# A change to a kernel

A Trainium2 kernel in raw Bass. Each change is traced through the code before it is run; then its result is given, and at the end why.

## The inputs

The reference program's inputs, by name, type and shape:

~~~text
L0_attn_x: float32 [2, 2048, 256]
L0_attn_W_in: float32 [256, 1024]
L0_attn_conv_w: float32 [4, 1, 512]
L0_attn_conv_b: float32 [512]
L0_attn_W_x: float32 [512, 96]
L0_attn_W_dt: float32 [64, 512]
L0_attn_b_dt: float32 [512]
L0_attn_A_log: float32 [512, 16]
L0_attn_D: float32 [512]
L0_attn_W_out: float32 [512, 256]
L0_ffn_gate_w: float32 [15, 256]
L0_ffn_fc1_w: float32 [15, 512, 256]
L0_ffn_fc1_b: float32 [15, 512]
L0_ffn_geglu_mult: float32 [15, 256]
L0_ffn_fc2_w: float32 [15, 256, 256]
L0_ffn_fc2_b: float32 [15, 256]
L0_ffn_s_fc1_w: float32 [1024, 256]
L0_ffn_s_fc1_b: float32 [1024]
L0_ffn_s_geglu_mult: float32 [512]
L0_ffn_s_fc2_w: float32 [256, 512]
L0_ffn_s_fc2_b: float32 [256]
~~~

## The kernel

This version passes the check below. Parts that the changes do not touch are left out, as marked.

~~~python
import concourse.bass as bass
from concourse import mybir
from contextlib import ExitStack
def mamba_moe_block(nc, x, w_in, conv_w, conv_b, w_x, w_dt, b_dt, a_log, d_skip, w_out, gate_w,
                    packs, fc2_b, ident_in, tri_in, prio_in, restart_in, tiles_in, rows_in, out):
    fp32 = mybir.dt.float32
    u32 = mybir.dt.uint32
    ALU = mybir.AluOpType
    ACT = mybir.ActivationFunctionType
    AX = mybir.AxisListType
    P = 128
    B, L, DM = x.shape
    KM = DM // P
    ND = w_out.shape[1]
    DIN = ND * P
# ... lines 16 to 20 left out
    TC = 512
    NT = TC // P
    CPB = L // TC
    NC = B * CPB
    TT = NC * NT
    E = gate_w.shape[2]
    TOPK = 3
    NF = 2
    F = NF * P
    W1, B1, W2, MU = 0, KM * 2 * F, KM * 2 * F + 2 * NF, KM * 2 * F + 2 * NF + NF * DM
    PACK = MU + NF
    ST = 256
    NST = ST // P
    NS = 2
    NG = N // NS
    DAR = 4
    SLOT_TILES = (TOPK * B * L + E * (ST - 1)) // ST
    TILES_IN = tiles_in.shape[1]
    MAXT = B * L // ST
    assert packs.shape[2] == PACK and packs.shape[0] == E + 2 and NC % 2 == 0
    assert SLOT_TILES <= TILES_IN
    xf = x.rearrange("b (t p) d -> p (b t) d", p=P)
    xc = x.rearrange("b (c t p) d -> (b c) p t d", p=P, t=NT)
    outc = out.rearrange("b (c t p) d -> (b c) p t d", p=P, t=NT)
    def dram(name, shape):
        return nc.dram_tensor(name, shape, fp32, kind="Internal").ap()
    bc_dram = dram("bc_rows", [2, 2, N, TC])
    xnT_dram = dram("xn_transposed", [NC, P, KM * TC])
# ... lines 49 to 54 stand in the diff
    xsl = x_slots.rearrange("(g t p) d -> g p t d", p=P, t=NST)
    yr = y_rows[TRASH:TRASH + TOPK * B * L, :].rearrange("(k c t p) d -> k c p t d", k=TOPK, t=NT, p=P)
    ctx = ExitStack()
    with ctx:
        def sb(name, shape, dt=fp32):
            return ctx.enter_context(nc.sbuf_tensor(name, shape, dt))
        def pb(name):
            return ctx.enter_context(nc.psum_tensor(name, [P, 512], fp32))
        def sem(name):
            return ctx.enter_context(nc.semaphore(name))
        ident = sb("ident", [P, P])
        tiles = sb("tiles", [P, TILES_IN])
        rows_of = sb("rows_of", [P, NC * TOPK * NT + 2 * NST])
        win = sb("win", [P, KM, 2 * DIN])
        wx = sb("wx", [P, ND, XD])
        wdt = sb("wdt", [R, DIN])
        wout = sb("wout", [P, ND, DM])
        gw = sb("gw", [P, KM, E])
        cw = sb("cw", [P, ND, TAPS])
        cb = sb("cb", [P, ND])
        bdt = sb("bdt", [P, ND])
        al = sb("al", [P, ND * N])
        am = sb("am", [P, ND * N])
# ... lines 78 to 84 stand in the diff
                             for i in range(4))
        U = [U0, U1]
        gy = [region[:, i * TOPK * NT * DM:(i + 1) * TOPK * NT * DM].rearrange("p (k d) -> p k d", d=DM)
              for i in range(2)]
        scanbuf = sb("scanbuf", [P, 12 * NS * TC])
        tables = [scanbuf[:, i * TT * E:(i + 1) * TT * E] for i in range(14)]
        lgT = [scanbuf[0:E, (14 + i) * TC:(15 + i) * TC] for i in range(2)]
        def group(i):
            return scanbuf[:, i * NS * TC:(i + 1) * NS * TC].rearrange("p (n t) -> p n t", n=NS)
        h = [group(i) for i in range(3)]
        hC = [group(3 + i) for i in range(3)]
        dA = [group(6 + i) for i in range(DAR)]
        se = [group(10)[:, i, :] for i in range(2)]
        sw = [group(11)[:, i, :] for i in range(2)]
        spreadbuf = sb("spreadbuf", [P, 4 * NS * TC])
        Bb = [spreadbuf[:, i * NS * TC:(i + 1) * NS * TC].rearrange("p (n t) -> p n t", n=NS) for i in (0, 1)]
        Cb = [spreadbuf[:, i * NS * TC:(i + 1) * NS * TC].rearrange("p (n t) -> p n t", n=NS) for i in (2, 3)]
        sresT = sb("sresT", [P, NT, 2 * P])
        gT = sb("gT", [P, 2, NT, P])
        early, early2 = sresT[:, :, :].rearrange("p t d -> p (t d)"), gT[:, :, :, :].rearrange("p i t d -> p (i t d)")
        tri, ones = early[:, 0:P], early[:, P:2 * P]
        st = early[:, 2 * P:2 * P + TT * 6]
        lo = 2 * P + TT * 6
        mean, var, dev, rstd, ra, rb = (early[:, lo + i * TT:lo + (i + 1) * TT] for i in range(6))
        top = early[:, lo + 6 * TT:lo + 9 * TT].rearrange("p (k t) -> p k t", k=TOPK)
        prio, restart = early2[:, 0:TT * E], early2[:, TT * E:2 * TT * E]
        big = scanbuf[:, 8 * NS * TC:8 * NS * TC + TILES_IN * E]
        xn_early = [group(8 + i) for i in range(2)]
        comb = sb("comb", [P, TT * (E + 1)])
        cnt = sb("cnt", [P, E])
        one_e = sb("one_e", [P, E])
        incl = sb("incl", [P, E])
        base = sb("base", [P, E])
        tef = sb("tef", [P, TILES_IN])
        te = sb("te", [P, TILES_IN], u32)
        slot = sb("slot", [P, NC * TOPK * NT], u32)
        wk = sb("wk", [P, NC * TOPK * NT])
        ix = [sb(f"ix{i}", [P, TOPK * NT], u32) for i in range(4)]
        xa = sb("xa", [P, 2, NT, DM])
        xnT = [sb(f"xnT{i}", [P, KM, TC]) for i in range(2)]
        xnTs = sb("xnTs", [P, KM, TC])
        xr = sb("xr", [P, ND, HALO + TC])
        xdb = sb("xdb", [XD, TC])
        combT = sb("combT", [E + 1, TC])
        state = sb("state", [P, ND * N])
        wp = [sb(f"wp{i}", [P, PACK]) for i in range(2)]
# ... lines 131 to 137 stand in the diff
        def expert(i, n):
            at = 2 * NST * ROW + i * 512
            return moebuf[:, at:at + 512].rearrange("p (n t) -> p n t", n=n)
        xsT, ys, eact = ([expert(2 * k + i, n) for i in range(2)] for k, n in enumerate((KM, NST, NF)))
        iy = [sb(f"iy{i}", [P, NST], u32) for i in range(4)]
        trash = [rows_of[:, NC * TOPK * NT + i * NST:NC * TOPK * NT + (i + 1) * NST] for i in range(2)]
        y = [pb(f"y{i}") for i in range(4)]
        fh = [pb(f"fh{i}") for i in range(3)]
        po = pb("po")
        dBu, yT = y[0:2], y[2:4]
        s_mark = sem("waits_taken")
        s_const0 = sem("routing_constants_loaded")
        s_const = sem("constants_loaded")
        s_am = sem("decay_exponentiated")
        s_init = sem("constants_set")
        s_made = sem("constants_made")
        s_xq = [sem(f"x_quarter_{i}") for i in range(4)]
        s_v = sem("vector_steps")
        s_bn = sem("row_statistics")
        s_var = sem("variance_ready")
        s_sd = sem("deviation_ready")
        s_xn = sem("xn_ready")
        s_T = sem("xn_transposed_psum")
        s_xnT = sem("xnT_copied")
        s_xts = [sem(f"xnT_stored_{i}") for i in range(2)]
        s_xrs = [sem(f"xn_rows_stored_{i}") for i in range(4)]
        s_rt = sem("routing_done")
# ... lines 165 to 171 left out
        s_zf = sem("slots_zeroed")
# ... lines 173 to 202 left out
        s_t1 = sem("softplus_rounding")
        s_t2 = sem("softplus_corrected")
        s_dl = sem("delta_ready")
        s_du = sem("du_ready")
        s_dA = sem("dA_ready")
        s_dBu = sem("dBu_ready")
        s_h = sem("h_ready")
        s_st = sem("state_kept")
        s_hC = sem("hC_ready")
        s_ns = sem("y_accumulated")
        s_yg = sem("y_gated")
        s_mw = [sem(f"expert_fc1_weights_{i}") for i in range(2)]
        s_mv = [sem(f"expert_fc2_weights_{i}") for i in range(2)]
        s_mx = [sem(f"slot_rows_{i}") for i in range(2)]
        s_mw2 = sem("expert_fc2_scaled")
        s_mT = sem("slot_rows_transposed")
        s_mTc = sem("slot_rowsT_copied")
        s_mf1 = sem("expert_gate_half_ready")
        s_mf2 = sem("expert_up_half_ready")
        s_mg = sem("expert_gelu_ready")
        s_ma = sem("expert_product_ready")
        s_m2 = sem("expert_fc2_ready")
        s_my = sem("slot_out_copied")
        s_mys = [sem(f"slot_out_scattered_{i}") for i in range(2)]
        s_row = sem("row_numbers_staged")
        s_iy = sem("output_rows_made")
        s_gy = [sem(f"rows_gathered_{i}") for i in range(2)]
# ... lines 230 to 235 stand in the diff
        VFRONT = 4
        NQ = NC * 2 * 2 * NG
        LEAD = 3
        side = [("inx", 0, j) for j in range(ND)] + [("xp", 0), ("dt", 0, 0), ("dt", 0, 1)]
        for c in range(NC):
            side += [("dt", c, 2)] + [("back", c - 1, 2)] * (c > 0)
            side += [("dt", c, 3)] + [("back", c - 1, 3)] * (c > 0)
            side += [("out", c - 1, 0), ("out", c - 1, 1)] * (c > 0)
            side += [("inx", c + 1, j) for j in range(ND)] * (c < NC - 1)
            side += [("ct", c), ("res", c, 0), ("res", c, 1), ("res", c, 2), ("res", c, 3), ("back", c, 0)]
            side += [("xp", c + 1), ("dt", c + 1, 0)] * (c < NC - 1) + [("back", c, 1)]
            side += [("dt", c + 1, 1)] * (c < NC - 1)
        side += [("back", NC - 1, 2), ("back", NC - 1, 3), ("out", NC - 1, 0), ("out", NC - 1, 1)]
        before = {job: i for i, job in enumerate(side)}
        def after(*job):
            return before[job] + 1
        def at_least(eng, sem, count):
            if count > 0:
                eng.wait_ge(sem, count)
        def place(q):
            return q // 32, q % 32 // 16, q % 16 // 2, q % 32 // 16 * 2 + q % 2, q // 2
        FIRST, PERIOD = 69, 3
        SHARED, SPERIOD = 2, 8
        SCATTER = 8
        gate_bank = (fh[0], fh[1], fh[2], fh[0])
        up_bank = (fh[1], fh[2], fh[0], fh[1])
        out_bank = (fh[2], fh[0])
# ... lines 263 to 265 left out
        def shared_at(s):
            c, step = divmod(s - SHARED, SPERIOD)
            return (c, step) if 0 <= c < NC else (None, None)
# ... lines 269 to 273 left out
        def over_e(r):
            return r.unsqueeze(2).to_broadcast([P, TT, E])
# ... lines 276 to 284 left out
        def _(sp):
# ... lines 286 to 288 left out
            for i in range(4):
                sp.dma_start(xall[:, i * 8 * DM:(i + 1) * 8 * DM].rearrange("p (t d) -> p t d", d=DM),
                             xf[:, i * 8:(i + 1) * 8, :]).then_inc(s_xq[i], 16)
# ... lines 292 to 361 left out
            for s in range(NQ):
# ... lines 363 to 368 left out
                if tile_at(s, -2) is not None:
# ... lines 370 to 372 left out
                elif tile_at(s, -1) is not None:
                    load_fc2(tile_at(s, -1), weights)
                if tile_at(s, 2) is not None and tile_at(s, 2) + 2 < SLOT_TILES:
# ... lines 376 to 379 left out
                turn, step = divmod(s - SHARED, SPERIOD)
                if step == 5 and 2 <= turn < NC - 1:
                    load_shared_xnT(turn + 1)
                if step == 0 and 1 <= turn <= NC:
                    store_shared(turn - 1)
                if step == 2 and 1 <= turn < NC:
# ... lines 386 to 389 left out
                if unit is not None and unit[0] == 0 and unit[1] == TOPK - 1 and unit[3] == 0:
# ... lines 391 to 427 left out
        def _(pe):
# ... lines 429 to 450 left out
            def rank():
                pe.wait_ge(s_init, INIT)
# ... lines 453 to 455 left out
            def shared_in(c, f, half):
                if half == 0:
                    if f < 2:
                        at_least(pe, s_oc, 2 * c)
                        at_least(pe, s_a, ND * c)
                    elif f == 3:
                        pe.wait_ge(s_g, ND * c + 1)
                    bank = gate_bank[f]
                else:
                    if f < 3:
                        pe.wait_ge(s_g, ND * c + f + 2)
                    else:
                        pe.wait_ge(s_a, ND * c + 1)
                    bank = up_bank[f]
                if c >= 2 and half == 0 and f == 0:
                    pe.wait_ge(s_xsh, (c - 1) * 16)
                src = xnT[c] if c < 2 else xnTs
                ft = f % NF + (0 if half else NF)
                for m in range(KM):
                    mm = pe.matmul(bank[:, :], w1[f // NF][:, m, ft * P:(ft + 1) * P], src[:, m, :],
                                   start=(m == 0), stop=(m == KM - 1))
                mm.then_inc(s_f1, 1)
            def shared_out(c, half, t):
                pe.wait_ge(s_a, ND * c + ND)
                tok = (half * 2 + t) * P
                for f in range(ND):
                    mm = pe.matmul(out_bank[half][:, t * DM:(t + 1) * DM], act[:, f, tok:tok + P],
                                   w2[f // NF][:, f % NF, :], start=(f == 0), stop=(f == ND - 1))
                if t == 1:
                    mm.then_inc(s_o, 1)
# ... lines 486 to 495 left out
            def gate_project(c, i):
                enter("res", c, i)
                lo = DIN + i // 2 * 2 * P
                for t in range(2):
                    tok = (i % 2 * 2 + t) * P
                    for m in range(KM):
                        mm = pe.matmul(po[:, t * 2 * P:(t + 1) * 2 * P], xnT[c % 2][:, m, tok:tok + P],
                                       win[:, m, lo:lo + 2 * P], start=(m == 0), stop=(m == KM - 1))
# ... lines 504 to 527 left out
            def out_project(c, half, t):
# ... lines 529 to 531 left out
                rows = po[:, t * DM:(t + 1) * DM]
                pe.matmul(rows, combT[:, tok:tok + P], b2[:, :], start=True, stop=False)
                for d in range(ND):
                    mm = pe.matmul(rows, gated[:, d, tok:tok + P], wout[:, d, :], start=False, stop=(d == ND - 1))
# ... lines 536 to 546 left out
            def expert_in(i, bank, first, done):
                for f in range(NF):
                    ft = first + f
# ... lines 550 to 582 left out
                for i in range(NS):
                    for t in range(NT):
                        mm = pe.matmul(yT[q % 2][:, t * P:(t + 1) * P], hC[q % 3][:, i, t * P:(t + 1) * P],
                                       ident[:, :], is_transpose=True, start=False, stop=False,
                                       skip_group_check=True)
                mm.then_inc(s_ns, 1)
            for c in range(NC):
                turn_xn(c)
                if c >= 1:
                    logits(c - 1)
                if c >= 2:
                    turn_logits(c - 2)
                if c == 2:
                    pe.wait_ge(s_const, NCONST)
                if 2 <= c < 2 + ND:
                    in_project(0, c - 2)
            logits(NC - 1)
            turn_logits(NC - 2)
            turn_logits(NC - 1)
            x_project(0, 0)
            x_project(0, 1)
            step_project(0, 0)
            step_project(0, 1)
            rank()
            pe.wait_ge(s_rkc, 1)
            pe.wait_ge(s_made, 1 + ND)
            pe.wait_ge(s_ws2, 2)
            for s in range(NQ):
# ... lines 611 to 616 stand in the diff
                    step_project(c, 3)
                elif r in (1, 3) and c > 0:
                    turn_back(c - 1, 2 + r // 2)
                elif r in (4, 5, 6, 7) and c > 0:
                    out_project(c - 1, (r - 4) // 2, r % 2)
                elif r in (8, 9, 10, 11) and c + 1 < NC:
                    in_project(c + 1, r - 8)
                elif r == 12:
                    turn_weights(c)
                elif r == 13:
                    gate_project(c, 0)
                elif r == 17:
                    gate_project(c, 2)
                elif r == 19:
                    turn_back(c, 0)
                elif r in (20, 21) and c + 1 < NC:
                    x_project(c + 1, r - 20)
                elif r == 22 and c + 1 < NC:
                    step_project(c + 1, 0)
                elif r == 23:
# ... lines 637 to 651 stand in the diff
                    expert_out(tile_at(s, 4))
                if tile_at(s, 2) is not None:
                    expert_up(tile_at(s, 2))
                if tile_at(s, -1) is not None:
                    turn_rows(tile_at(s, -1))
                if r == 14:
                    gate_project(c, 1)
                elif r == 18:
                    gate_project(c, 3)
            state_sum(NQ - 2)
            state_sum(NQ - 1)
            for s in range(NQ, FIRST + PERIOD * (SLOT_TILES - 1) + 5):
                if tile_at(s, 4) is not None:
                    expert_out(tile_at(s, 4))
                if tile_at(s, 2) is not None:
                    expert_up(tile_at(s, 2))
            turn_back(NC - 1, 2)
            turn_back(NC - 1, 3)
            for half in range(2):
                out_project(NC - 1, half, 0)
                out_project(NC - 1, half, 1)
        @block.scalar
# ... lines 674 to 683 stand in the diff
                    sa.wait_ge(s_lgT, c - 1)
                    sa.wait_ge(s_xts[c % 2], (c // 2 - 1) * 16)
                dst = xnT[c] if c < 2 else xn_early[c % 2]
                for m in range(KM):
                    sa.activation(dst[:, m, :], y[2 * (c % 2) + m][:, :], ACT.Copy).then_inc(s_xnT, 1)
                if c >= 2:
                    sa.wait_ge(s_xnT, (c + 1) * KM)
                    sa.dma_start(xnT_dram[c].rearrange("p (k t) -> p k t", k=KM), dst).then_inc(s_xts[c % 2], 16)
            def copy_logits(c):
                sa.wait_ge(s_lgT, c + 1)
                at_least(sa, s_lgf, c - 1)
                sa.activation(lgT[c % 2], fh[c % 2][0:E, :], ACT.Copy).then_inc(s_lgTc, 1)
            def exp_and_log():
                sa.preload_act_table_set("natural_log_exp_and_others")
            def take_inx(c, j):
                sa.wait_ge(s_sf, after("inx", c, j))
                sa.wait_ge(s_halo, c + 1)
                if c < 2:
                    sa.wait_ge(s_xrs[c], 32)
                    sa.wait_ge(s_T, 2 * c + 2)
                sa.activation(xr[:, j, HALO:], po[:, :], ACT.Copy)
                at_least(sa, s_ns, 32 * (c - 2) + 18)
                at_least(sa, s_du, (c - 1) * ND)
                sa.activation(U[c % 2][:, j, :], po[:, :], ACT.Identity, scale=cw[:, j, HALO:TAPS],
                              bias=cb[:, j:j + 1]).then_inc(s_sv, 1)
            def silu_u(c, j):
                sa.wait_ge(s_tap, c * ND * HALO + (5, 6, 11, 12)[j])
                sa.activation(U[c % 2][:, j, :], U[c % 2][:, j, :], ACT.Silu).then_inc(s_u, 1)
            def silu_gate(c, i):
                sa.wait_ge(s_sf, after("res", c, i))
                at_least(sa, s_yg, 2 * (2 * c + i // 2))
                if c == 0 and i == 0:
                    sa.wait_ge(s_rt, 1)
                half = i % 2
                sa.activation(sresT[:, 2 * half:2 * half + 2, :], po[:, :].rearrange("p (t d) -> p t d", t=2),
# ... lines 719 to 724 stand in the diff
                sa.activation(combT[:, :], po[0:E + 1, :], ACT.Copy).then_inc(s_sv, 1)
            def take_xp(c):
                sa.wait_ge(s_sf, after("xp", c))
                at_least(sa, s_bcd, c * 16)
                sa.activation(xdb[:, :], po[0:XD, :], ACT.Copy).then_inc(s_sv, 1)
            def softplus_split(c, d):
                m = c * ND + d
                sa.wait_ge(s_sf, after("dt", c, d))
                at_least(sa, s_t2, m - 1)
                sa.activation(se[d % 2], po[:, :], ACT.Abs, bias=bdt[:, d:d + 1]).then_inc(s_ab, 1)
                at_least(sa, s_dA, 32 * (c - 1) + 16 * (d // 2) + 14 + d % 2 + 1)
                at_least(sa, s_du, m - ND + 1)
                if c == 0:
                    sa.wait_ge(s_xrs[2], 32)
                sa.activation(delta[:, d, :], po[:, :], ACT.Relu, bias=bdt[:, d:d + 1]).then_inc(s_sv, 1)
            def softplus_exp(c, d):
                sa.wait_ge(s_ab, c * ND + d + 1)
                sa.activation(se[d % 2], se[d % 2], ACT.Exp, scale=-1.0).then_inc(s_ex, 1)
            def softplus_sum(c, d):
                m = c * ND + d
                sa.wait_ge(s_ex, m + 1)
                at_least(sa, s_l, m - 1)
                at_least(sa, s_t1, m - 1)
                sa.activation(sw[d % 2], se[d % 2], ACT.Identity, bias=1.0).then_inc(s_w, 1)
            def softplus_log(c, d):
                sa.wait_ge(s_w, c * ND + d + 1)
                at_least(sa, s_dBu, 2 * (32 * (c - 1) + 16 * (d // 2) + 14 + d % 2 + 1))
# ... lines 752 to 770 left out
                for f in range(NF):
                    e = sa.activation(w2[i % 2][:, f, :], w2[i % 2][:, f, :], ACT.Copy,
                                      scale=wp[i % 2][:, MU + f:MU + f + 1])
                e.then_inc(s_mw2, 1)
            def gelu(i):
                sa.wait_ge(s_mf1, i + 1)
                at_least(sa, s_m2, i - 1)
                for f in range(NF):
                    e = sa.activation(eact[i % 2][:, f, :], fh[1][:, f * ST:(f + 1) * ST], ACT.Gelu,
                                      bias=wp[i % 2][:, B1 + NF + f:B1 + NF + f + 1])
                e.then_inc(s_mg, 1)
                exp_and_log()
            def copy_out(i):
                sa.wait_ge(s_m2, i + 1)
                at_least(sa, s_mys[i % 2], i // 2 * NST * 16)
                sa.activation(ys[i % 2][:, :, :], fh[0][:, :].rearrange("p (t d) -> p t d", d=DM), ACT.Copy)\
                    .then_inc(s_my, 1)
            def shared_gelu(c, f):
                sa.wait_ge(s_f1, 8 * c + f + 1)
                at_least(sa, s_o, 2 * c)
                sa.activation(act[:, f, :], gate_bank[f][:, :], ACT.Gelu,
                              bias=wp[f // NF][:, B1 + NF + f % NF:B1 + NF + f % NF + 1]).then_inc(s_g, 1)
            for c in range(NC):
                copy_xnT(c)
                if c >= 1:
                    copy_logits(c - 1)
                if 2 <= c < 2 + ND:
                    if c == 2:
# ... lines 799 to 807 stand in the diff
            sa.wait_ge(s_lsub, 1)
            sa.activation(tables[1], tables[1], ACT.Exp).then_inc(s_lexp, 1)
            sa.activation(am[:, :], al[:, :], ACT.Exp).then_inc(s_am, 1)
            take_xp(0)
            for d in range(2):
                softplus_split(0, d)
            for d in range(2):
                softplus_exp(0, d)
            for d in range(2):
                softplus_sum(0, d)
            for d in range(2):
                softplus_log(0, d)
            sa.wait_ge(s_made, 1 + ND)
            sa.wait_ge(s_rt, 1)
            for q in range(LEAD):
                decay(q)
            for s in range(NQ):
                c, r = s // 32, s % 32
                if s + LEAD < NQ:
                    decay(s + LEAD)
                sc, step = shared_at(s)
                if step == 1:
                    for f in range(ND):
                        shared_gelu(sc, f)
                    exp_and_log()
                if tile_at(s, 0) is not None:
                    copy_rowsT(tile_at(s, 0))
                if tile_at(s, 1) is not None:
                    gelu(tile_at(s, 1))
                if tile_at(s, 5) is not None:
                    copy_out(tile_at(s, 5))
                if tile_at(s, 2) is not None:
# ... lines 840 to 884 left out
                    if c + 1 < NC:
                        softplus_exp(c + 1, 0)
                elif r == 24 and c + 1 < NC:
                    softplus_split(c + 1, 1)
                    softplus_sum(c + 1, 0)
                elif r == 25 and c + 1 < NC:
                    softplus_log(c + 1, 0)
                    softplus_exp(c + 1, 1)
                elif r == 26 and c + 1 < NC:
                    softplus_sum(c + 1, 1)
                elif r == 27 and c + 1 < NC:
                    softplus_log(c + 1, 1)
            for s in range(NQ, FIRST + PERIOD * (SLOT_TILES - 1) + 6):
                if tile_at(s, 5) is not None:
                    copy_out(tile_at(s, 5))
                if tile_at(s, 2) is not None:
                    scale_fc2(tile_at(s, 2))
            take_back(NC - 1, 2)
            take_back(NC - 1, 3)
            for q in range(2):
                sa.wait_ge(s_mys[q], SLOT_TILES // 2 * NST * 16)
            sa.wait_ge(s_yg, NC * ND)
            for c, q, turn in pairs(sa):
                sa.wait_ge(s_ga, c - 1 + CR)
                plain(sa)
                for k in range(TOPK):
                    sa.dma_start(gy[q][:, k * NT:(k + 1) * NT, :], yr[k, bass.ds(c, 1)]
# ... lines 912 to 929 stand in the diff
                        gp.wait_ge(s_st2[j], (turn + 1) * 16)
                    at_least(gp, s_sc[j], turn * (TOPK * NT * 16) + k * (NT * 16))
                    gp.tensor_copy(ix[j][:, k * NT:(k + 1) * NT], slot[:, lo:lo + NT]).then_inc(s_row, 1)
                    gp.tensor_copy(stage[j][:, :, DM], rows_of[:, lo:lo + NT]).then_inc(s_row, 1)
                    gp.wait_ge(s_row, 2 * unit + 2)
                for t in (2 * half, 2 * half + 1):
                    gp.indirect_dma_start(x_slots[:, :],
                                          bass.IndirectOffsetOnAxis(ix[j][:, k * NT + t:k * NT + t + 1], 0),
                                          stage[j][:, t, :], None).then_inc(s_sc[j], 16)
            def keep(q):
                c, p, g, d, k = place(q)
                at = d * N + g * NS
                gp.tensor_copy(state[:, at:at + NS], h[q % 3][:, :, TC - 1]).then_inc(s_st, 1)
            def read_out(q):
                c, p, g, d, k = place(q)
                if q % 2 == 0:
                    gp.wait_ge(s_C[k % 2], (k // 2 + 1) * 16)
                at_least(gp, s_ns, q - 2)
                if q + 1 < NQ:
                    gp.wait_ge(s_dBu, 2 * q + 4)
                gp.tensor_tensor(hC[q % 3], h[q % 3], Cb[k % 2], ALU.mult).then_inc(s_hC, 1)
            def scatter(i, t):
                if t == 0:
                    gp.wait_ge(s_my, i + 1)
                    gp.wait_ge(s_iy, i + 1)
                gp.indirect_dma_start(y_rows[:, :], bass.IndirectOffsetOnAxis(iy[i % 4][:, t:t + 1], 0),
                                      ys[i % 2][:, t, :], None).then_inc(s_mys[i % 2], 16)
            for q in range(NQ):
                gp.wait_ge(s_h, 2 * q + 2)
# ... lines 959 to 961 left out
                if scatter_at(q) is not None:
                    spread(*scatter_at(q))
                if tile_at(q, 6) is not None:
                    scatter(tile_at(q, 6), 0)
                elif tile_at(q, 7) is not None:
                    scatter(tile_at(q, 7), 1)
            for s in range(NQ, FIRST + PERIOD * (SLOT_TILES - 1) + 8):
                if tile_at(s, 6) is not None:
                    scatter(tile_at(s, 6), 0)
                elif tile_at(s, 7) is not None:
                    scatter(tile_at(s, 7), 1)
        @block.vector
        def _(dv):
# ... lines 975 to 995 left out
            def scan(q, i):
# ... lines 997 to 1001 left out
                first = c % CPB == 0
                if not first:
                    dv.wait_ge(s_st, kept(q - 32))
                dv.tensor_tensor_scan(h[q % 3][:, i, :], dA[q % DAR][:, i, :], dBu[i][:, :],
                                      0.0 if first else state[:, at:at + 1], ALU.mult, ALU.add).then_inc(s_h, 1)
            def tap(c, j, k):
# ... lines 1008 to 1013 left out
                dv.scalar_tensor_tensor(out=U[c % 2][:, j, :], in0=xr[:, j, k:k + TC], scalar=cw[:, j, k:k + 1],
                                        in1=U[c % 2][:, j, :], op0=ALU.mult, op1=ALU.add).then_inc(s_tap, 1)
            def keep_halo(c):
                dv.wait_ge(s_tap, (c + 1) * ND * HALO)
                if (c + 1) % CPB:
                    dv.tensor_copy(xr[:, :, 0:HALO], xr[:, :, TC:TC + HALO]).then_inc(s_halo, 1)
# ... lines 1020 to 1044 left out
            def add_out(c, half):
                dv.wait_ge(s_sf, after("out", c, half))
                dv.wait_ge(s_xa[1], (c + 1) * 16)
                rows = xa[:, 1, 2 * half:2 * half + 2, :]
                dv.tensor_tensor(rows, rows, po[:, :].rearrange("p (t d) -> p t d", d=DM), ALU.add).then_inc(s_sv, 1)
# ... lines 1050 to 1059 left out
            def add_shared(c, half):
                dv.wait_ge(s_o, 2 * c + half + 1)
                dv.wait_ge(s_xa[0], (c + 1) * 16)
                rows = xa[:, 0, 2 * half:2 * half + 2, :]
                dv.tensor_tensor(rows, rows, out_bank[half][:, :].rearrange("p (t d) -> p t d", d=DM), ALU.add)\
# ... lines 1065 to 1075 left out
            for i in range(4):
                dv.wait_ge(s_xq[i], 16)
# ... lines 1078 to 1099 left out
                    row = xall[:, bass.ds(j * DM, DM)]
                    dv.tensor_scalar(row, row, mean[:, bass.ds(j, 1)], rstd[:, bass.ds(j, 1)], ALU.subtract,
                                     ALU.mult).then_inc(s_xn, 1)
            dv.wait_ge(s_const, NCONST)
            for d in range(ND):
                dv.tensor_scalar(dskip[:, d, :], ident[:, :], dsk[:, d:d + 1], None, ALU.mult).then_inc(s_made, 1)
            dv.wait_ge(s_ws, 32)
            def scale_w2(i, inc_sem):
                for f in range(NF):
                    m = dv.tensor_scalar(w2[i][:, f, :], w2[i][:, f, :], wp[i][:, MU + f:MU + f + 1], None, ALU.mult)
                m.then_inc(inc_sem, 1)
            for i in range(2):
                scale_w2(i, s_ws2)
            sc, lg, sm, mask = (by_tile(tables[i]) for i in range(4))
            oh = [by_tile(tables[4 + k]) for k in range(TOPK)]
            eq, tot, inc, exc, pos = (tables[7 + i] for i in range(5))
            pr = by_tile(prio)
            def choose(k):
                left = sm if k else sc
                fr.chain(dv.tensor_reduce(top[:, k, :], left, AX.X, ALU.max))
                fr.chain(dv.tensor_tensor(by_tile(eq), left, over_e(top[:, k, :]), ALU.is_equal))
                fr.chain(dv.tensor_tensor(by_tile(eq), by_tile(eq), pr, ALU.mult))
                fr.chain(dv.tensor_reduce(rb[:, :], by_tile(eq), AX.X, ALU.max))
                fr.chain(dv.tensor_tensor(oh[k], by_tile(eq), over_e(rb[:, :]), ALU.is_equal))
                fr.chain(dv.scalar_tensor_tensor(out=tables[2], in0=tables[4 + k], scalar=-2.0,
                                                 in1=tables[2] if k else tables[0], op0=ALU.mult, op1=ALU.add))
            for pair in (0, 2):
                for k in range(HALO):
# ... lines 1128 to 1133 stand in the diff
            fr.chain(dv.tensor_reduce(ra[:, :], sc, AX.X, ALU.max))
            dv.tensor_tensor(lg, sc, over_e(ra[:, :]), ALU.subtract).then_inc(s_lsub, 1)
            dv.wait_ge(s_lexp, 1)
            fr.chain(dv.tensor_reduce(ra[:, :], lg, AX.X, ALU.add))
            fr.chain(dv.reciprocal(rb[:, :], ra[:, :]))
            fr.chain(dv.tensor_tensor(sc, lg, over_e(rb[:, :]), ALU.mult))
            choose(0)
            choose(1)
            choose(2)
            dv.tensor_scalar(tables[3], tables[2], 0.0, None, ALU.is_lt).then_inc(s_mask, 1)
            fr.chain(dv.tensor_tensor(ra[:, :], top[:, 0, :], top[:, 1, :], ALU.add))
            fr.chain(dv.tensor_tensor(ra[:, :], ra[:, :], top[:, 2, :], ALU.add))
            fr.chain(dv.tensor_scalar(ra[:, :], ra[:, :], 1e-20, None, ALU.add))
            fr.chain(dv.reciprocal(rb[:, :], ra[:, :]))
            wk4 = wk[:, :].rearrange("p (c k t) -> p k c t", k=TOPK, t=NT)
            for k in range(TOPK):
                fr.done(dv.tensor_tensor(wk4[:, k], top[:, k, :].rearrange("p (c t) -> p c t", t=NT),
                                         rb[:, :].rearrange("p (c t) -> p c t", t=NT), ALU.mult))
            fr.chain(dv.tensor_tensor(by_tile(eq), sc, mask, ALU.mult))
            fr.chain(dv.tensor_tensor(comb[:, :].rearrange("p (t e) -> p t e", e=E + 1)[:, :, 0:E], by_tile(eq),
                                      over_e(rb[:, :]), ALU.mult))
            for d in range(2):
                rounding(0, d)
            for d in range(2):
                corrected(0, d)
            for d in range(2):
                add_log(0, d)
# ... lines 1161 to 1174 left out
            fr.chain(dv.tensor_tensor(cmp, n_e.to_broadcast([P, E, MAXT]),
                                      tef[:, 0:MAXT].unsqueeze(1).to_broadcast([P, E, MAXT]), ALU.is_gt))
# ... lines 1177 to 1180 left out
            fr.chain(dv.tensor_tensor(exc.rearrange("p (e t) -> p e t", e=E), exc.rearrange("p (e t) -> p e t", e=E),
                                      base[:, :].unsqueeze(2).to_broadcast([P, E, TT]), ALU.add))
            fr.chain(dv.tensor_tensor(by_tile(pos), exc.rearrange("p (e t) -> p t e", e=E),
                                      by_tile(pos), ALU.add))
            slot4 = slot[:, :].rearrange("p (c k t) -> p k c t", k=TOPK, t=NT)
            for k in range(TOPK):
                fr.chain(dv.tensor_tensor(by_tile(eq), by_tile(pos), oh[k], ALU.mult))
                fr.chain(dv.tensor_reduce(ra[:, :], by_tile(eq), AX.X, ALU.add))
                dv.tensor_copy(slot4[:, k], ra[:, :].rearrange("p (c t) -> p c t", t=NT)).then_inc(s_slot, 1)
                dv.wait_ge(s_slot, k + 1)
            big3 = big[:, :].rearrange("p (g e) -> p g e", e=E)
            fr.chain(dv.tensor_tensor(big3, tiles[:, :].unsqueeze(2).to_broadcast([P, TILES_IN, E]),
                                      incl[:, :].unsqueeze(1).to_broadcast([P, TILES_IN, E]), ALU.is_ge))
            fr.chain(dv.tensor_reduce(tef[:, :], big3, AX.X, ALU.add))
            dv.tensor_scalar(te[:, :], tef[:, :], float(E - 1), None, ALU.min).then_inc(s_slot, 1)
            dv.sem_inc(s_rt, 1)
            dv.wait_ge(s_am, 1)
            dv.tensor_scalar(am[:, :], am[:, :], -1.0, None, ALU.mult).then_inc(s_made, 1)
            for q in range(NQ):
                c, r = q // 32, q % 32
                drive(q, 0)
                drive(q, 1)
                scan(q, 0)
                scan(q, 1)
                sc, step = shared_at(q)
                if step in (2, 3):
                    shared_product(sc, 2 * step - 4)
                    shared_product(sc, 2 * step - 3)
                elif step in (5, 7):
                    add_shared(sc, step // 2 - 2)
                if tile_at(q, 3) is not None:
# ... lines 1212 to 1219 stand in the diff
                    output_rows(tile_at(q, 1))
                if r == 3:
                    rounding(c, 2)
                elif r == 4:
                    corrected(c, 2)
                elif r == 5:
                    add_log(c, 2)
                    rounding(c, 3)
                elif r == 6:
                    make_du(c, 2)
                    corrected(c, 3)
                elif r == 7:
                    add_log(c, 3)
                elif r == 8:
                    make_du(c, 3)
                elif c + 1 < NC:
                    if r in (10, 11, 12):
                        tap(c + 1, 0, r - 10)
                        tap(c + 1, 1, r - 10)
                    elif r in (13, 14, 15):
                        tap(c + 1, 2, r - 13)
                        tap(c + 1, 3, r - 13)
                    elif r == 16 and c + 2 < NC:
                        keep_halo(c + 1)
                    elif r == 25:
                        rounding(c + 1, 0)
                    elif r == 26:
                        corrected(c + 1, 0)
                    elif r == 27:
                        add_log(c + 1, 0)
                        rounding(c + 1, 1)
                    elif r == 28:
                        make_du(c + 1, 0)
                        corrected(c + 1, 1)
                    elif r == 29:
# ... lines 1255 to 1260 stand in the diff
            gate(NC - 1, 2)
            gate(NC - 1, 3)
            add_out(NC - 1, 0)
            add_out(NC - 1, 1)
            for c, q, turn in pairs(dv):
                dv.wait_ge(s_xa[q], (turn + (1 + NC)) * 16)
                dv.wait_ge(s_gy[q], (turn + 1) * (TOPK * 16))
                for k in range(TOPK):
                    if k:
                        dv.wait_ge(s_gv, c * ((TOPK - 1) * NT) + k * NT)
                    for t in range(NT):
                        row = xa[:, q, t, :]
                        m = dv.scalar_tensor_tensor(out=row, in0=gy[q][:, k * NT + t, :],
                                                    scalar=wk[:, bass.ds(c * (TOPK * NT) + k * NT + t, 1)], in1=row,
                                                    op0=ALU.mult, op1=ALU.add)
                        if k < TOPK - 1:
                            m.then_inc(s_gv, 1)
                        elif t == NT - 1:
                            m.then_inc(s_ga, 1)
def kernel(**inputs):
    import numpy as _np
    import concourse.bacc as _bacc
    from concourse import mybir as _mybir
    from concourse.bass_utils import run_bass_kernel_spmd as _run
    a = {k[3:]: _np.asarray(v) for k, v in inputs.items()}
    P = 128
    E = a["ffn_gate_w"].shape[0]
    DM = a["attn_x"].shape[2]
# ... lines 1289 to 1292 left out
    def half(m, lo, axis=0):
        return _np.take(m, range(lo, lo + F), axis=axis)
# ... lines 1295 to 1297 left out
    mult = [m for m in a["ffn_geglu_mult"]]
    fc2 = [m for m in a["ffn_fc2_w"]]
    for lo in range(0, FS, F):
        fc1.append(_np.concatenate([half(s1, lo), half(s1, FS + lo)]))
        fc1_b.append(_np.concatenate([half(s1b, lo), half(s1b, FS + lo)]))
        mult.append(half(a["ffn_s_geglu_mult"], lo))
        fc2.append(half(a["ffn_s_fc2_w"], lo, 1))
# ... lines 1305 to 1310 left out
    T = a["attn_x"].shape[0] * a["attn_x"].shape[1] // P
    restart = _np.ones((P, E, T), _np.float32)
    restart[:, :, 0] = 0
    TOPK, NT, TRASH = 3, 4, 512
    p, c, k, t = _np.ogrid[:P, :T // NT, :TOPK, :NT]
    rows = _np.concatenate([(TRASH + k * T * P + (c * NT + t) * P + p).reshape(P, -1),
                            _np.arange(P)[:, None] + P * _np.arange(TRASH // P)], 1).astype(_np.float32)
    data = {
# ... lines 1319 to 1329 left out
        "rows": rows,
# ... lines 1331 to 1341 left out
~~~

## The check

Each version is built for the chip and then run in the instruction-level simulator with its race detector on. The run must end, and the outputs must be finite and agree with the reference within bounds. A version can fail by a data race, a semaphore race, a deadlock, NaN or inf, wrong values, a read of memory that it has not written, or a refusal by the build. The simulator fills memory that was never written with NaN and refuses most reads of bytes that still belong to an earlier tile. The race detector takes semaphore waits and drains, with what follows from them, as order. Queue order serves between TensorE's matmuls and transposes, except in the row-tile case below; on another engine it does not order a compute instruction's write after an earlier compute instruction's read, whatever the distance. It also counts as data races, when nothing orders them, two engines on one PSUM bank and 32-partition quadrant, reads included; two matmuls from different row tiles of one tiling mode into one bank and quadrant; and two Pool instructions in which different Q7 cores both read or both write the same 16 partitions, the cores being counted from each operand's start partition. A wait on an engine's compute instruction covers its earlier compute instructions. Most reads of SBUF or PSUM bytes last written under another tensor's name are refused, padding included.

## Change 1, to the kernel above

~~~diff
--- before.py
+++ after.py
@@ -49,6 +49,7 @@
     xn_dram = dram("xn_rows", [NC, P, NT * DM])
     part = dram("partial_sums", [NC, P, NT * DM])
     ROW = DM + 1
+    ZR = ND * TC // ROW
     TRASH = 2 * ST
     x_slots = dram("slot_inputs", [SLOT_TILES * ST, ROW])
     y_rows = dram("expert_outputs", [TRASH + TOPK * B * L, DM])
@@ -78,7 +79,6 @@
         dsk = sb("dsk", [P, ND])
         dskip = sb("dskip", [P, ND, P])
         b2 = sb("b2", [E + 1, DM])
-        zero = sb("zero", [P, ROW])
         region = sb("region", [P, TT * DM])
         xall = region
         U0, U1, delta, du = (region[:, i * ND * TC:(i + 1) * ND * TC].rearrange("p (d t) -> p d t", d=ND)
@@ -131,7 +131,9 @@
         w1 = [w[:, W1:B1].rearrange("p (k f) -> p k f", k=KM) for w in wp]
         w2 = [w[:, W2:MU].rearrange("p (k f) -> p k f", k=NF) for w in wp]
         act = sb("act", [P, ND, TC])
-        gated = sb("gated", [P, ND, TC])
+        gatedbuf = sb("gatedbuf", [P, ND * TC])
+        gated = gatedbuf[:, :].rearrange("p (d t) -> p d t", d=ND)
+        zero = gatedbuf[:, 0:ZR * ROW].rearrange("p (r d) -> p r d", d=ROW)
         moebuf = sb("moebuf", [P, 4 * NT * ROW])
         stage = [moebuf[:, i * NT * ROW:(i + 1) * NT * ROW].rearrange("p (t d) -> p t d", d=ROW) for i in range(4)]
         xs = [moebuf[:, i * NST * ROW:(i + 1) * NST * ROW].rearrange("p (t d) -> p t d", d=ROW) for i in range(2)]
@@ -230,6 +232,7 @@
         s_ga = sem("gathered_added")
         s_gv = sem("gathered_steps")
         ROWS = SLOT_TILES * ST // P
+        fills = [(lo, min(ZR, ROWS - lo)) for lo in range(0, ROWS, ZR)]
         CR = 2 * ND
         NCONST = 15 * 16
         INIT = 4
@@ -611,6 +614,15 @@
                 c, r = s // 32, s % 32
                 if s >= 2:
                     state_sum(s - 2)
+                sc, step = shared_at(s)
+                if step in (0, 1):
+                    shared_in(sc, 2 * step, 0)
+                    shared_in(sc, 2 * step + 1, 0)
+                elif step in (2, 3):
+                    shared_in(sc, 2 * step - 4, 1)
+                    shared_in(sc, 2 * step - 3, 1)
+                elif step is not None:
+                    shared_out(sc, step // 2 - 2, step % 2)
                 if r == 0:
                     step_project(c, 2)
                 elif r == 2:
@@ -637,15 +649,6 @@
                     turn_back(c, 1)
                 elif r == 24 and c + 1 < NC:
                     step_project(c + 1, 1)
-                sc, step = shared_at(s)
-                if step in (0, 1):
-                    shared_in(sc, 2 * step, 0)
-                    shared_in(sc, 2 * step + 1, 0)
-                elif step in (2, 3):
-                    shared_in(sc, 2 * step - 4, 1)
-                    shared_in(sc, 2 * step - 3, 1)
-                elif step is not None:
-                    shared_out(sc, step // 2 - 2, step % 2)
                 if tile_at(s, 0) is not None:
                     expert_gate(tile_at(s, 0))
                 if tile_at(s, 4) is not None:
@@ -674,10 +677,6 @@
         def _(sa):
             sa.wait_ge(s_var, 1)
             sa.activation(dev[:, :], var[:, :], ACT.Sqrt).then_inc(s_sd, 1)
-            slots_by_p = x_slots.rearrange("(p r) d -> p r d", p=P)
-            def zero_fill(first, rows):
-                sa.dma_start(slots_by_p[:, first:first + rows, :], zero[:, :].unsqueeze(1).to_broadcast([P, rows, ROW]))\
-                    .then_inc(s_zf, 16)
             def copy_xnT(c):
                 sa.wait_ge(s_T, c + 1)
                 if c >= 4:
@@ -719,6 +718,8 @@
                               ACT.Silu).then_inc(s_sv, 1)
             def take_back(c, d):
                 sa.wait_ge(s_sf, after("back", c, d))
+                if c == 0 and d == 0:
+                    sa.wait_ge(s_zf, len(fills) * 16)
                 sa.activation(gated[:, d, :], po[:, :], ACT.Copy).then_inc(s_sv, 1)
             def take_weights(c):
                 sa.wait_ge(s_sf, after("ct", c))
@@ -799,9 +800,6 @@
                         sa.wait_ge(s_const, NCONST)
                     take_inx(0, c - 2)
             copy_logits(NC - 1)
-            sa.wait_ge(s_init, INIT)
-            for i in range(4):
-                zero_fill(i * (ROWS // 4), ROWS // 4)
             for j in range(ND):
                 silu_u(0, j)
             exp_and_log()
@@ -912,18 +910,24 @@
                                  .rearrange("a p t d -> (a p) t d")).then_inc(s_gy[q], 16)
         @block.gpsimd
         def _(gp):
-            gp.memset(zero[:, :], 0.0).then_inc(s_init, 1)
+            gp.memset(gatedbuf[:, :], 0.0).then_inc(s_init, 1)
             gp.memset(ones[:, :], 1.0).then_inc(s_init, 1)
             gp.memset(one_e[:, :], 1.0).then_inc(s_init, 1)
             gp.memset(comb[:, :], 1.0).then_inc(s_init, 1)
             gp.sem_inc(s_ga, CR)
+            for i in range(4):
+                gp.wait_ge(s_xq[i], 16)
+            gp.wait_ge(s_init, INIT)
+            slots_by_p = x_slots.rearrange("(p r) d -> p r d", p=P)
+            for lo, n in fills:
+                gp.dma_start(slots_by_p[:, lo:lo + n, :], zero[:, 0:n, :]).then_inc(s_zf, 16)
             def spread(turn, k, j, half):
                 c = turn * 4 + j
                 lo = c * (TOPK * NT) + k * NT
                 unit = turn * (4 * TOPK) + k * 4 + j
                 if half == 0:
                     if unit == 0:
-                        gp.wait_ge(s_zf, 4 * 16)
+                        gp.wait_ge(s_zf, len(fills) * 16)
                     if turn == 0:
                         gp.wait_ge(s_slot, k + 1)
                     if k == 0:
@@ -1128,6 +1132,7 @@
                     tap(0, pair, k)
                     tap(0, pair + 1, k)
             keep_halo(0)
+            dv.wait_ge(s_init, INIT)
             dv.wait_ge(s_lgf, NC)
             fr.chain(dv.tensor_copy(tables[0], fh[2][:, 0:TT * E]))
             dv.sem_inc(s_lgc, 1)
@@ -1212,8 +1217,6 @@
                     expert_product(tile_at(q, 3))
                 if r in (0, 1) and c > 0:
                     gate(c - 1, 2 + r)
-                elif r in (5, 7) and c > 0:
-                    add_out(c - 1, r // 2 - 2)
                 elif r in (16, 17):
                     gate(c, r - 16)
                 if tile_at(q, 1) is not None:
@@ -1255,6 +1258,8 @@
                         add_log(c + 1, 1)
                     elif r == 30:
                         make_du(c + 1, 1)
+                if r in (5, 7) and c > 0:
+                    add_out(c - 1, r // 2 - 2)
             for s in range(NQ, FIRST + PERIOD * (SLOT_TILES - 1) + 4):
                 if tile_at(s, 3) is not None:
                     expert_product(tile_at(s, 3))
~~~

### Trace

1. Hunks in order:
 - `ZR = ND * TC // ROW` is a new constant.
 - The tensor `zero` is dropped.
 - `gated` becomes a view of `gatedbuf`, and `zero` becomes a view of its first `ZR * ROW` columns.
 - `fills` lists row ranges.
 - On PE, the shared-expert block moves from after the r-chain to before it (banks fh, s_f1, s_o).
 - `zero_fill` leaves the scalar engine.
 - `take_back(0, 0)` gains a wait on s_zf.
 - Scalar loses `sa.wait_ge(s_init, INIT)` and the four fills.
 - Pool memsets `gatedbuf`, waits on s_xq and s_init, and issues the fills; `spread` waits for the new total.
 - Vector gains `dv.wait_ge(s_init, INIT)`.
 - `add_out` moves to the end of the vector iteration (po, xa[:, 1], s_sv).

2. Sizes. `po` holds two rows of DM in 512 columns, so DM = 256 and ROW = 257. The four U/delta/du parts and the r = 8..11 jobs give ND = 4, so ND*TC = 2048. ZR = 2048 // 257 = 7, and 7 * 257 = 1799 ≤ 2048, so the view stays inside the tensor. Each partition runs 7196 contiguous bytes. SBUF use falls by one ROW.

3. Do the fills cover every row? `fills` steps 0, 7, 14, … with `min(ZR, ROWS - lo)`, so the last piece is short if needed and none overlap. For ROWS = 126 that is 18 pieces and a total of 288. Both waits use `len(fills) * 16`. Several DMAs share s_zf, but only the full total is awaited, and the Trainium skill's DMA page says the full count means all data has landed. Coverage is complete whatever ROWS is.

4. Are the source bytes written before the fills read them? `gp.memset(gatedbuf[:, :], 0.0)` increments s_init, as do three more memsets, for a total of 4 = INIT. `gp.wait_ge(s_init, INIT)` precedes the DMAs, so no Pool queue order is relied on. The name is `gatedbuf` for both writer and reader. s_xq[i] reaches 16 from SP loads that wait on nothing printed after Pool. No cycle arises.

5. Can something write `gated` while a fill still reads it? The printed writer is `sa.activation(gated[:, d, :], po...)` in `take_back`. Side order puts ("back", 0, 0) before every other back job, and it waits for the whole s_zf total. Later calls on scalar follow that wait. The completed fills were issued after Pool's own `gp.wait_ge(s_init, INIT)`, which covers the memset, so the memset is ordered too. `out_project` reads `gated` after the copies. The body of `gate` is left out; silu_gate's wait on s_yg and the turn_back order show it feeding gT, ahead of the back transposes.

6. Scatter against fill in x_slots: `spread` at unit 0 waits `len(fills) * 16` before its first indirect DMA. Later units come after it on Pool, and slot loads depend on the scatters. This closes as the old `4 * 16` did.

7. What went with the removed scalar wait? It ordered Pool's memsets of `comb` and `one_e` before the vector's writes and reads, through scalar's Exp and s_lexp. The vector now waits on s_init itself, before s_lgf and before any printed use of `comb`. `ones` is read by `rank` on PE, which has `pe.wait_ge(s_init, INIT)`. Scalar's later write of sresT over `ones` waits s_rt, which follows the vector's own wait and the rank result. The ordering is kept.

8. PE order: are the fh banks still free? The waits travel inside `shared_in` and `shared_out`. For turn c, gate f = 0, 1 use fh0, fh1 after s_oc 2c. f = 2 uses fh2 under the same wait, and f = 3 uses fh0 after s_g 4c+1. Up half 0, 1, 2 use fh1, fh2, fh0 after s_g 4c+2, +3, +4. Up half 3 uses fh1 after s_a 4c+1. Output uses fh2, fh0 after s_a 4c+4. The side jobs use `po` alone. No bank relied on the old position. The first shared job is at s = 2, after both the logits and rank.

9. Can shared work, now first, wait on something only the delayed side job releases? Step 0 sits at r = 2, 10, 18, 26 and needs add_shared from dv index s-1. At s = 18 that is dv 17, where add_shared precedes `gate(c, 1)`; dv 16's gate needs state sums up to q = 14, issued at PE s = 16, and res 0, 1 from r = 13, 14. All are earlier.

10. Step 1 (r = 3, 11, 19, 27) needs s_g 4c+1 from scalar index s, where `shared_gelu` follows only `decay(s + LEAD)`. decay at s reuses dA of q = s-1, hence dv indices up to s-2 and the scan of s-1. Scalar indices up to s-1 need PE jobs. The printed part shows split(c+1, 1) at r = 24 with PE's job also at r = 24, which is the same index, not a later one. Part of scalar's r-chain is left out, so this rests on that pattern; r = 11 would need scalar 10 to await the job of PE r = 11 to hang, and nothing printed does.

11. Steps 2 and 3: the up half 3 at step 3 needs product 0 of dv index s-1, itself fed by PE step 2. Steps 4 to 7 need the products of dv step 3, issued ahead of that iteration's side work. At r = 5 dv needs PE's shared_in first and then out_project; PE now issues exactly that order.

12. Later `add_out`: at r = 5 it comes after `add_log(c, 2)` and `rounding(c, 3)`, at r = 7 after `add_log(c, 3)`. Those need softplus work from dt(c, 3), which is PE r = 2 and precedes "out" in `side`. PE out half 1 at r = 6 waits for half 0 to be taken, while dv 5 needs no PE work beyond r = 5. By analogy with r = 24..27, scalar's log for d = 3 falls near index 5, before the inx jobs at r = 8 that await add_out. The new `if` sits in the loop body, not under `c + 1 < NC`, so c = NC-1 still runs it.

13. Does s_sv become ambiguous? `po` is a single bank whose jobs are entered one after another, so scalar and vector increments stay in side order. `add_out` still waits s_sf and s_xa[1], and writes only xa[:, 1]. `output_rows` now precedes it at late tiles; its iy ring is four deep, and tile i-4 scatters by index base+3i-5, ahead of base+3i+1.

14. Operand legality: Pool memsets SBUF, and its DMA is SBUF to DRAM in fp32 with partitions in dim 0. That is allowed.

15. Weighing: the riskiest new access is the fill DMA's read of `gatedbuf` against the copy in `take_back`, closed by `sa.wait_ge(s_zf, len(fills) * 16)`. The remaining doubt is a hang through scalar's unprinted r-chain. A pass is forecast.

Verdict before the run: it passes the check (chance of passing: 85 in 100).

### Result

The version passed the check. It also gave the right result on a Trainium2 chip.

## Why change 1 passed

A near version failed with a data race:

~~~text
RaceCondition: Single-core race (core 0)
WRITE(comb) without proper synchronization with prior op WRITE(comb) which is Pool instruction #8, but this WRITE is only synchronized with Pool instructions through #4.
Prior Instruction I-10684 :  PL Memset out=[dt.float32@comb_set:[[512, 128], [1, 512]]] mode=Const constant=1065353216  update:S[constants_set]++1
Current Instruction I-13476 : DVE TensorTensor wait:S[vector_steps]>=38 out=[dt.float32@comb_set:[[512, 128], [16, 32], [1, 15]]] in=[dt.float32@scanbuf_set+3360:[[12288, 128], [1, 480]], dt.float32@sresT_set+608:[[1024, 128], [1, 32], [0, 15]]] op=AluOpType.mult  update:S[vector_steps]++1
~~~

From that version to this one:

~~~diff
--- before.py
+++ after.py
@@ -1133,4 +1133,5 @@
                     tap(0, pair + 1, k)
             keep_halo(0)
+            dv.wait_ge(s_init, INIT)
             dv.wait_ge(s_lgf, NC)
             fr.chain(dv.tensor_copy(tables[0], fh[2][:, 0:TT * E]))
~~~

The weak point is the start-up order of `comb`. Pool sets it with `gp.memset(comb[:, :], 1.0)`, and the vector engine later overwrites E of every E + 1 columns. Before the change, scalar ran `sa.wait_ge(s_init, INIT)` ahead of its fills. Its later `ACT.Exp` on `tables[1]` raised s_lexp, and `dv.wait_ge(s_lexp, 1)` passed that order to the vector engine. Moving the fills to Pool removes the scalar wait and breaks that path. Pool's own `gp.wait_ge(s_init, INIT)` reaches the vector engine through no wait before the write of `comb`, and no printed vector wait before that write depends on PE's wait in `rank()`.

`dv.wait_ge(s_init, INIT)` restores the order directly. INIT is 4, and four Pool memsets each add 1, so the wait covers the one on `comb`. The near version lacks only this line. Its message names the pair: the Pool Memset of all 512 columns of `comb` (I-10684, Pool #8), and the DVE multiply writing 32 groups of 15 (I-13476), ordered only through Pool #4.

The deciding rule comes from the code and the message: a wait removed with a block may also have ordered another engine's accesses. The skill's overview agrees that engines synchronize only through semaphores. The version also gave the right result on the chip.

The trace in hindsight. The forecast was right. Step 7 decided it: it followed the removed scalar wait through Exp and s_lexp to the vector engine's use of `comb`, and closed it with the new vector wait, exactly where the near version fails. Step 3 took 126 rows only as an example; the message's 32 groups of 15 give TT = 32 and E = 15, so SLOT_TILES is 16113 // 256 = 62 and ROWS is 124, still 18 pieces and a total of 288. Steps 10 and 12 rested on the left-out scalar chain, partly by analogy, and step 5 on the left-out body of `gate`. The completed simulator run settles the hang doubt, and the chip run gave the right result.

To carry over. When a block moves to another engine and takes its semaphore wait along, list every buffer that wait ordered, including those reached by other engines through later semaphores, and find a wait that still covers each.
